# A change to a kernel

A Trainium2 kernel in raw Bass. Each change is traced through the code before it is run; then its result is given, and at the end why.

## The inputs

From the reference program:

~~~python
kernel_name = 'mk_macaron_d1_jaxref_r8_fdc081'
_drawn_inputs = setup_inputs
def setup_inputs(seed: int=0):
    np.random.seed(seed)
    _w = jnp.asarray
    def _L0_attn_setup():
        import jax, jax.numpy as jnp
        import numpy as np
        EMBED_DIM = 128
        NUM_HEADS = 16
        HEAD_DIM = EMBED_DIM // NUM_HEADS
        MASKED = True
        key = jax.random.key(seed)
        ks = jax.random.split(key, 9)
        B, S, E = (4, 256, EMBED_DIM)
        sc = 1.0 / np.sqrt(E)
        return {'x': jax.random.normal(ks[0], (B, S, E), jnp.float32), 'wq': jax.random.normal(ks[1], (E, E), jnp.float32) * sc, 'bq': jax.random.normal(ks[2], (E,), jnp.float32) * 0.02, 'wk': jax.random.normal(ks[3], (E, E), jnp.float32) * sc, 'bk': jax.random.normal(ks[4], (E,), jnp.float32) * 0.02, 'wv': jax.random.normal(ks[5], (E, E), jnp.float32) * sc, 'bv': jax.random.normal(ks[6], (E,), jnp.float32) * 0.02, 'wo': jax.random.normal(ks[7], (E, E), jnp.float32) * sc, 'bo': jax.random.normal(ks[8], (E,), jnp.float32) * 0.02}
    _L0_attn_in = _L0_attn_setup()
    def _L0_ffn_setup():
        import jax, jax.numpy as jnp
        import numpy as np
        N_EXP = 8
        TOP_K = 2
        CAPACITY_FACTOR = 1.25
        key = jax.random.key(seed)
        ks = jax.random.split(key, 5)
        B, T, D = (4, 128, 128)
        H = 4 * D
        E = N_EXP
        x = jax.random.normal(ks[0], (B, T, D), jnp.float32)
        gate_w = jax.random.normal(ks[1], (D, E), jnp.float32) * 0.02
        c_fc = jax.random.normal(ks[2], (E, D, H), jnp.float32) * 0.02
        fc_bias = jnp.zeros((E, 1, H), jnp.float32)
        c_proj = jax.random.normal(ks[3], (E, H, D), jnp.float32) * 0.02
        proj_bias = jnp.zeros((E, 1, D), jnp.float32)
        return dict(x=x, gate_w=gate_w, c_fc=c_fc, fc_bias=fc_bias, c_proj=c_proj, proj_bias=proj_bias)
    _L0_ffn_in = _L0_ffn_setup()
    _d = {'L0_attn_x': _L0_attn_in['x'], 'L0_attn_wq': _L0_attn_in['wq'], 'L0_attn_bq': _L0_attn_in['bq'], 'L0_attn_wk': _L0_attn_in['wk'], 'L0_attn_bk': _L0_attn_in['bk'], 'L0_attn_wv': _L0_attn_in['wv'], 'L0_attn_bv': _L0_attn_in['bv'], 'L0_attn_wo': _L0_attn_in['wo'], 'L0_attn_bo': _L0_attn_in['bo'], 'L0_ffn_gate_w': _L0_ffn_in['gate_w'], 'L0_ffn_c_fc': _L0_ffn_in['c_fc'], 'L0_ffn_fc_bias': _L0_ffn_in['fc_bias'], 'L0_ffn_c_proj': _L0_ffn_in['c_proj'], 'L0_ffn_proj_bias': _L0_ffn_in['proj_bias']}
    _x0 = _d['L0_attn_x']
    _d['L0_attn_x'] = jax.random.normal(jax.random.fold_in(jax.random.key(seed), 1), (4, 1024, 128), dtype=_x0.dtype)
    del _x0
    return _d
def setup_inputs(seed=0):
    import zlib
    import numpy as np
    out = dict(_drawn_inputs(seed))
    spreads = {'L0_ffn_fc_bias': (0.0, 0.452), 'L0_ffn_proj_bias': (0.0, 0.1)}
    factors = {'L0_attn_bq': 8.0, 'L0_attn_bk': 8.0, 'L0_attn_bo': 2.694}
    for name, (base, spread) in spreads.items():
        noise = np.random.default_rng([zlib.crc32(name.encode()), seed]).standard_normal(out[name].shape)
        drawn = base * np.exp(spread * noise) if base else spread * noise
        out[name] = jnp.asarray(drawn.astype(out[name].dtype))
    for name, factor in factors.items():
        out[name] = (out[name] * factor).astype(out[name].dtype)
    return out
~~~

## The kernel

This version passes the check below. Parts that the changes do not touch are left out, as marked.

~~~python
import concourse.bass as bass
from concourse import mybir
from contextlib import ExitStack
def macaron_block_kernel(nc, x, wq, bq, wk, bk, wv, bv, wo, bo, gate_w, c_fc, fc_bias, c_proj, proj_bias, out):
    f32, bf16, i32 = mybir.dt.float32, mybir.dt.bfloat16, mybir.dt.int32
    ALU, ACT, AX = mybir.AluOpType, mybir.ActivationFunctionType, mybir.AxisListType
    P = 128
    B, S, D = x.shape
    N = B * S
    E, _, F = c_fc.shape
    FB = F // P
    T = S // P
    NT = N // P
    NH, DH = 16, D // 16
    TOPK = 2
    CAP = int(1.25 * N * TOPK / E)
    CT = CAP // P
    EPS = 1e-5
    NEG = -3.0e38
    ROW = D + 4
    C_ID, C_P0, C_P1 = D, D + 1, D + 2
    SKIP = 1.0e6
    HS = 4
    NG = NH // HS
# ... lines 25 to 30 stand in the diff
    UNITS = [(1, k) for k in range(T)] + [(0, k) for k in range(T // 2)]
    NU = len(UNITS)
    UNITS_LAST = UNITS[T:] + UNITS[:T]
    def units_of(last):
        return UNITS_LAST if last else UNITS
    def second_from(last):
        return T // 2 if last else T
    def unit_queries(u, last=False):
        hf, kb = units_of(last)[u]
        q0 = max(hf * HALF, kb * P)
        return q0, (hf + 1) * HALF - q0
    MASKED = [u for u in range(NU) if UNITS[u][1] * P >= UNITS[u][0] * HALF]
    MASKED_LAST = [u for u in range(NU) if UNITS_LAST[u][1] * P >= UNITS_LAST[u][0] * HALF]
    def masked_of(last):
        return MASKED_LAST if last else MASKED
    HB = T // 2
    M_COLS = 10
    M_DIAG = 6
# ... lines 49 to 77 left out
    SLOT = {use: i % 3 for i, use in enumerate(RING)}
# ... lines 79 to 113 left out
    PRO = ["x_t0", "q0", "k0", "v0", "x_t1", "q1", "k1", "v1", ("max1", 0)]
    FIRST_USES, MID_USES, LAST_USES = bank_uses(True, False), bank_uses(False, False), bank_uses(False, True)
# ... lines 116 to 123 left out
    q_stack = nc.dram_tensor("q_stack", [B * NH * KS, S], bf16, kind="Internal").ap()
    k_stack = nc.dram_tensor("k_stack", [B * NH * KS, S], bf16, kind="Internal").ap()
    max_rows = nc.dram_tensor("max_rows", [2 * 3 * HS, HALF], bf16, kind="Internal").ap()
    whole = ExitStack()
    with whole:
# ... lines 129 to 132 left out
        def sem(name):
            return whole.enter_context(nc.semaphore(name))
        sb = maker(whole)
        two_banks = [whole.enter_context(nc.psum_tensor(f"banks{i}", [P, 2, 512], f32)) for i in range(4)]
        bank = [two_banks[i // 2][:, i % 2, :] for i in range(8)]
        ident = sb("ident", [P, P])
        identb = sb("identb", [P, P], bf16)
        before = sb("before", [P, P], bf16)
# ... lines 141 to 146 left out
        tok_id = sb("tok_id", [P, T])
        slot_of = sb("slot_of", [P, CT])
        sign = sb("sign", [P, T, TOPK])
        slot0 = sb("slot0", [P, T, TOPK])
        taken = sb("taken", [P, TOPK, E])
        firsts = sb("firsts", [P, E])
        seconds = sb("seconds", [P, E])
        total = sb("total", [P, E])
        is_first = sb("is_first", [P, E, CT])
        is_used = sb("is_used", [P, E, CT])
        window = sb("window", [P, E], i32)
        y_row = sb("y_row", [P, NT + T, TOPK], i32)
        y_w = sb("y_w", [P, NT, TOPK])
        e_base = sb("e_base", [P, E])
        iota_i = sb("iota_i", [P, 64], i32)
        iota_w = sb("iota_w", [P, P + E * CT], i32)
        wqT, wkT, wvT, woT = (sb(n, [P, P]) for n in ("wqT", "wkT", "wvT", "woT"))
        bq_c, bk_c = sb("bq_c", [P, 1]), sb("bk_c", [P, 1])
# ... lines 165 to 170 stand in the diff
        stat = sb("stat", [P, T, 6])
        mv = sb("mv", [P, T, 2])
        var_e = sb("var_e", [P, T])
        rstd = sb("rstd", [P, T])
        neg_mean = sb("neg_mean", [P, T])
        shift = sb("shift", [P, T])
        xT = sb("xT", [P, S])
        lg = sb("lg", [P, T, E])
        lg2 = sb("lg2", [P, T, E])
        eq = sb("eq", [P, T, E])
        cand = sb("cand", [P, T, E])
        top = sb("top", [P, T, TOPK])
        chosen = sb("chosen", [P, T, TOPK])
        hot = sb("hot", [P, T, TOPK, E], bf16)
        gap = sb("gap", [P, T])
        eg = sb("eg", [P, T])
        es = sb("es", [P, T])
        ranks = sb("ranks", [P, T, TOPK, E])
# ... lines 189 to 192 left out
        scattered = [sem("scattered")]
        rows_free = sem("rows_free")
        r_stat, r_rstd, r_shift, r_rows, r_hot, r_exp, r_idx, r_chain = (
            sem(n) for n in ("r_stat", "r_rstd", "r_shift", "r_rows", "r_hot", "r_exp", "r_idx", "r_chain"))
        passed = sem("passed")
# ... lines 198 to 211 left out
        class Steps:
            def __init__(self, eng, s, base, total):
                self.eng, self.s, self.base, self.total, self.k = eng, s, base, total, 0
            def __call__(self, ins):
                ins.then_inc(self.s, 1)
                self.k += 1
                self.eng.wait_ge(self.s, self.base + self.k)
# ... lines 219 to 226 left out
        def router_moments(dve, base):
            wait_apart(dve, r_chain, base + 1)
# ... lines 229 to 231 left out
            dve.wait_ge(r_chain, base + 2)
# ... lines 233 to 260 left out
        def router_top2(dve, lb, base, evac, evac_n):
            step = Steps(dve, r_chain, base, ROUTER_STEPS - 2)
# ... lines 263 to 267 left out
            def one_hot(l, k):
                wide = top[:, :, k:k + 1].broadcast_to([P, T, E])
# ... lines 270 to 272 left out
                return nc.vector.tensor_tensor(hot[:, :, k, :], place[:], chosen[:, :, k:k + 1].broadcast_to([P, T, E]),
# ... lines 274 to 276 left out
        def router_second(step):
            def one_hot(l, k):
                wide = top[:, :, k:k + 1].broadcast_to([P, T, E])
# ... lines 280 to 282 left out
                return nc.vector.tensor_tensor(hot[:, :, k, :], place[:], chosen[:, :, k:k + 1].broadcast_to([P, T, E]),
                                               ALU.is_equal)
            step(nc.vector.scalar_tensor_tensor(lg2[:], hot[:, :, 0, :], NEG, lg[:], ALU.mult, ALU.add))
# ... lines 286 to 301 left out
        def router_rank(rb, evac, step):
            W = TOPK * E
            tk = taken[:].rearrange("p k e -> p (k e)")
            step(nc.vector.tensor_tensor(ranks[:].rearrange("p t k e -> p t (k e)"),
                                         rb[:, 0:T * W].rearrange("p (t w) -> p t w", w=W),
                                         tk[:, None, :].broadcast_to([P, T, W]), ALU.add))
# ... lines 308 to 313 left out
        def router_places(step):
            nc.vector.tensor_scalar(over[:], rank[:], float(CAP), SKIP, ALU.is_ge, ALU.mult)
# ... lines 316 to 333 left out
        def router_windows(dve, s, at):
# ... lines 335 to 339 left out
            nc.vector.tensor_tensor(is_first[:], slot_of[:, None, :].broadcast_to([P, E, CT]),
                                    firsts[:, :, None].broadcast_to([P, E, CT]), ALU.is_lt).then_inc(s, 1)
            dve.wait_ge(s, at + 2)
            nc.vector.tensor_tensor(is_used[:], slot_of[:, None, :].broadcast_to([P, E, CT]),
                                    total[:, :, None].broadcast_to([P, E, CT]), ALU.is_lt).then_inc(s, 1)
# ... lines 345 to 349 left out
        def experts(tag, dest):
            rows_ld = [sem(f"rows_ld{tag}{i}") for i in range(2)]
            w_ld = [sem(f"w_ld{tag}{i}") for i in range(2)]
            t_full, t_evac, h_full, h_done, y_full, y_done, y_ready, added, e_chain = (
                sem(f"{n}{tag}") for n in ("t_full", "t_evac", "h_full", "h_done", "y_full", "y_done", "y_ready",
                                           "added", "e_chain"))
            with ExitStack() as part:
# ... lines 357 to 372 left out
                def _(sp):
# ... lines 374 to 378 left out
                    def load_weights(e, q):
# ... lines 380 to 384 left out
                        sp.dma_start(bpj[q][:], proj_bias.rearrange("e o d -> (e o) d")[bass.ds(e, 1), :]
                                     .broadcast_to([P, D])).then_inc(w_ld[q], 16)
# ... lines 387 to 444 left out
                def _(act):
                    def gelus(h, q):
                        e = 2 * h + q
                        for cc, (t0, n) in enumerate(CHUNKS):
# ... lines 449 to 459 left out
                def _(dve):
# ... lines 461 to 484 left out
                    def weighted(e, q, cc):
# ... lines 486 to 490 left out
                        nc.vector.tensor_tensor(y, y_bank[par][:, 0:n * P].rearrange("p (t d) -> p t d", d=D),
                                                bpj[q][:, None, :].broadcast_to([P, n, D]), ALU.add).then_inc(y_done, 1)
                        dve.wait_ge(y_done, c + 1)
                        nc.vector.tensor_tensor(y, y, pw[:, t0:t0 + n, None].broadcast_to([P, n, D]),
# ... lines 495 to 514 left out
                def _(pool):
                    def send(h, q):
                        e = 2 * h + q
                        wait_apart(pool, added, e * CT * 16)
                        for cc, (t0, n) in enumerate(CHUNKS):
                            wait_apart(pool, y_ready, NC * e + cc + 1)
                            for t in range(t0, t0 + n):
                                nc.gpsimd.indirect_dma_start(
                                    dest, bass.IndirectOffsetOnAxis(ap=ids[q][:, t:t + 1], axis=0), ys[q][:, t, :],
                                    None, bounds_check=N - 1, oob_is_err=False, compute_op=ALU.add).then_inc(added, 16)
                    pairs(nc.gpsimd, E // 2, send)
                    wait_apart(pool, added, E * CT * 16)
        U = NT // 2
        SLOTS = E * CT
        W = TOPK * E
        s_w, s_gate, s_zero = (sem(n) for n in ("s_w", "s_gate", "s_zero"))
        s_iota, s_const, s_cdve, s_wt = (sem(n) for n in ("s_iota", "s_const", "s_cdve", "s_wt"))
        x_ld = [sem(f"x_ld{i}") for i in range(B)]
        (x_stat, x_mom, x_pow, x_rstd, xt_full, xt_evac, lg_full, lg_done, hot_ok, gap_ok, exp_ok, rk_full, place_ok,
         a_eq, a_num, b_hot, table_full, slot_ok, d_chain) = (
            sem(n) for n in ("x_stat", "x_mom", "x_pow", "x_rstd", "xt_full", "xt_evac", "lg_full", "lg_done", "hot_ok",
                             "gap_ok", "exp_ok", "rk_full", "place_ok", "a_eq", "a_num", "b_hot", "table_full", "slot_ok",
                             "d_chain"))
        got = [[sem(f"got{i}{g}") for g in range(NC)] for i in range(2)]
# ... lines 539 to 545 stand in the diff
            sb1 = maker(part)
            wraw = sb1("wraw", [P, 4, P])
            braw = sb1("braw", [E * FB, P])
            xin = [sb1(f"xin{i}", [P, T, D]) for i in range(B)]
            xrow = [sb1(f"xrow{i}", [P, T, D]) for i in range(B)]
            xT1 = [sb1(f"xT1{i}", [P, S]) for i in range(2)]
            st1 = sb1("st1", [P, NT, 6])
            mv1 = sb1("mv1", [P, NT, 2])
            var1, rs1, nm1, sh1 = (sb1(n, [P, NT]) for n in ("var1", "rs1", "nm1", "sh1"))
            place1 = sb1("place1", [P, U, E])
            lgs, lgs2, eqs, cands = (sb1(n, [P, U, E]) for n in ("lgs", "lgs2", "eqs", "cands"))
            top1, chosen1, rank1, pos1 = (sb1(n, [P, NT, TOPK]) for n in ("top1", "chosen1", "rank1", "pos1"))
            hot1 = sb1("hot1", [P, NT, TOPK, E], bf16)
            gap1, eg1, es1, pr1, p21, fsel = (sb1(n, [P, NT]) for n in ("gap1", "eg1", "es1", "pr1", "p21", "fsel"))
            rks = sb1("rks", [P, U, W])
            fs1 = sb1("fs1", [P, NT, E])
            taken1 = [sb1(f"taken1{i}", [P, W]) for i in range(3)]
            over1 = sb1("over1", [P, U, TOPK])
# ... lines 564 to 591 left out
            def _(sp):
# ... lines 593 to 595 left out
                def load_weights(e):
# ... lines 597 to 600 left out
                    sp.dma_start(b_dn[q][:], proj_bias[e].broadcast_to([P, D])).then_inc(w1_ld[q], 16)
# ... lines 602 to 608 left out
                for e in range(E):
# ... lines 610 to 613 left out
                    for cc, (t0, n) in enumerate(CHUNKS):
# ... lines 615 to 624 left out
            def _(pool):
                nc.gpsimd.iota(iota_i[:, 0:CT], pattern=[[P, CT]], base=0, channel_multiplier=1)
                nc.gpsimd.iota(iota_i[:, 32:32 + T], pattern=[[P, T]], base=0, channel_multiplier=1)
                nc.gpsimd.iota(iota_i[:, 48:48 + E], pattern=[[-1, E]], base=E, channel_multiplier=0)
                nc.gpsimd.iota(iota_w[:, 0:P], pattern=[[1, P]], base=0, channel_multiplier=0)
                nc.gpsimd.iota(iota_w[:, P:P + SLOTS], pattern=[[1, SLOTS]], base=-SLOTS, channel_multiplier=0
                               ).then_inc(s_iota, 1)
                wait_apart(pool, s_cdve, 1)
                for tile_ in (ident, identb):
                    nc.gpsimd.affine_select(out=tile_[:], in_=tile_[:], compare_op=ALU.not_equal, fill=1.0, base=0,
                                            pattern=[[-1, P]], channel_multiplier=1).then_inc(s_const, 1)
                nc.gpsimd.affine_select(out=before[:], in_=before[:], compare_op=ALU.is_gt, fill=0.0, base=0,
                                        pattern=[[1, P]], channel_multiplier=-1).then_inc(s_const, 1)
                for b in range(B):
                    ts = slice(b * T, b * T + T)
                    pool.wait_ge(x_mom, b + 1)
                    nc.gpsimd.tensor_tensor(rs1[:, ts], var1[:, ts], half_neg[:], ALU.pow).then_inc(x_pow, 1)
                    pool.wait_ge(x_pow, b + 1)
# ... lines 643 to 648 stand in the diff
                    q = e % 2
                    wait(pool, tr_full, NC * (e - 1))
                    if e > 0:
                        pool.wait_ge(up_full, FB * (NC * (e - 1) + (2 if e == 1 else 1)))
                    for g, (t0, n) in enumerate(CHUNKS):
                        for t in range(t0, t0 + n):
                            nc.gpsimd.indirect_dma_start(
                                xe[q][:, t, :], None, xn_rows[:, :],
                                bass.IndirectOffsetOnAxis(ap=slot_tok[:, e * CT + t:e * CT + t + 1], axis=0),
                                bounds_check=N - 1, oob_is_err=False).then_inc(got[q][g], 16)
                for q in range(2):
                    for g, (t0, n) in enumerate(CHUNKS):
                        pool.wait_ge(got[q][g], 16 * n * E // 2)
            @block.vector
            def _(dve):
# ... lines 664 to 669 stand in the diff
                nc.vector.memset(taken1[0][:], 0.0)
                nc.vector.memset(zero[:], 0.0).then_inc(s_zero, 1)
                dve.wait_ge(s_const, 1)
                nc.vector.tensor_scalar(centre[:], ident[:], -1.0 / D, None, ALU.add).then_inc(gate_ok, 1)
                def stats(b):
                    dve.wait_ge(x_ld[b], 16)
                    for t in range(T):
                        i = nc.vector.bn_stats(st1[:, b * T + t, :], xin[b][:, t, :])
                    i.then_inc(x_stat, 1)
                    dve.wait_ge(x_stat, 2 * b + 1)
                    for t in range(T):
                        i = nc.vector.bn_aggr(mv1[:, b * T + t, :], st1[:, b * T + t, :])
                    i.then_inc(x_stat, 1)
                    dve.wait_ge(x_stat, 2 * b + 2)
                    ts = slice(b * T, b * T + T)
                    nc.vector.tensor_scalar(nm1[:, ts], mv1[:, ts, 0], -1.0, None, ALU.mult)
                    nc.vector.tensor_scalar(var1[:, ts], mv1[:, ts, 1], EPS, None, ALU.add).then_inc(x_mom, 1)
                for b in range(2):
# ... lines 688 to 698 left out
                nc.vector.tensor_copy(place[:], iota_i[:, None, 48:48 + E].broadcast_to([P, T, E]))
                nc.vector.tensor_copy(place1[:], iota_i[:, None, 48:48 + E].broadcast_to([P, U, E]))
# ... lines 701 to 709 left out
                def choose(c):
                    ts = slice(c * U, c * U + U)
# ... lines 712 to 716 left out
                    def one_hot(l, k):
                        step(nc.vector.tensor_tensor(eqs[:], l[:], top1[:, ts, k:k + 1].broadcast_to([P, U, E]),
# ... lines 719 to 721 left out
                        return nc.vector.tensor_tensor(hot1[:, ts, k, :], place1[:], chosen1[:, ts, k:k + 1]
                                                       .broadcast_to([P, U, E]), ALU.is_equal)
                    step(one_hot(lgs, 0))
                    step(nc.vector.scalar_tensor_tensor(lgs2[:], hot1[:, ts, 0, :], NEG, lgs[:], ALU.mult, ALU.add))
# ... lines 726 to 728 left out
                def rank(c):
                    ts = slice(c * U, c * U + U)
                    dve.wait_ge(rk_full, c + 1)
                    nc.vector.tensor_tensor(taken1[c + 1][:], taken1[c][:], rk_bank[c][:, U * W:U * W + W], ALU.add)
                    step(nc.vector.tensor_tensor(rks[:], rk_bank[c][:, 0:U * W].rearrange("p (t w) -> p t w", w=W),
                                                 taken1[c][:, None, :].broadcast_to([P, U, W]), ALU.add))
# ... lines 735 to 737 left out
                    nc.vector.tensor_scalar(over1[:], rank1[:, ts, :], float(CAP), SKIP, ALU.is_ge, ALU.mult)
# ... lines 739 to 747 left out
                def one_hots(c):
                    nc.vector.tensor_tensor(a_one[c][:], iota_high[:, None, None, :].broadcast_to([P, U, TOPK, SLOTS]),
                                            high_b[:, :, :, None].broadcast_to([P, U, TOPK, SLOTS]),
# ... lines 751 to 769 left out
                for n, w in enumerate((wqT, wkT, wvT, woT)):
# ... lines 771 to 773 left out
                step(nc.vector.tensor_tensor(is_first[:], slot_of[:, None, :].broadcast_to([P, E, CT]),
                                             firsts[:, :, None].broadcast_to([P, E, CT]), ALU.is_lt))
                dve.wait_ge(table_full, 2)
                wide = is_first[:].rearrange("p e t -> p (e t)")[:, None, :].broadcast_to([P, 2, SLOTS])
# ... lines 778 to 784 left out
                step(nc.vector.tensor_tensor(fs1[:], hot1[:, :, 1, :], firsts[:, None, :].broadcast_to([P, NT, E]), ALU.mult))
                step(nc.vector.tensor_reduce(fsel[:], fs1[:], AX.X, ALU.add))
                step(nc.vector.tensor_tensor(fsel[:], pos1[:, :, 1], fsel[:], ALU.is_ge))
# ... lines 788 to 807 left out
                def biased(e, q, use, cc):
# ... lines 809 to 813 left out
                    nc.vector.tensor_tensor(ye[q][:, t0:t0 + n, :], y_bank[(cc + NC * q) % 2][:, 0:n * P]
                                            .rearrange("p (t d) -> p t d", d=D),
                                            b_dn[q][:, None, :].broadcast_to([P, n, D]), ALU.add).then_inc(dn_done, 1)
# ... lines 817 to 835 left out
            def _(act):
                act.dma_start(gate[:], gate_w).then_inc(s_gate, 16)
                for n, w in enumerate((wq, wk, wv, wo)):
# ... lines 839 to 842 left out
                act.dma_start(bv_r[:], bv.rearrange("(o n) -> o n", o=1).broadcast_to([P, D])).then_inc(s_w, 16)
                act.dma_start(bo_r[:], bo.rearrange("(o n) -> o n", o=1).broadcast_to([P, D])).then_inc(s_w, 16)
# ... lines 845 to 856 left out
                act.wait_ge(gate_mm, 1)
                nc.scalar.copy(gate_c[:], bank[6][:, 424:424 + E]).then_inc(gate_ok, 1)
# ... lines 859 to 874 left out
                def gelus(h, q):
                    e = 2 * h + q
                    for cc, (t0, n) in enumerate(CHUNKS):
# ... lines 878 to 888 left out
            def _(pe):
# ... lines 890 to 898 left out
                def logits1(b):
                    if b == 0:
                        pe.wait_ge(gate_ok, 2)
# ... lines 902 to 927 left out
                pe.wait_ge(gate_ok, 1)
                nc.tensor.matmul(bank[6][:, 424:424 + E], centre[:], gate[:], start=True, stop=True).then_inc(gate_mm, 1)
# ... lines 930 to 997 left out
        m_full, m_done, s_full, e_done, masked, pv_done, o_done, c_full, c_evac, parts_ok, v_copied = (
            sem(n) for n in ("m_full", "m_done", "s_full", "e_done", "masked", "pv_done", "o_done", "c_full", "c_evac",
                             "parts_ok", "v_copied"))
        qa_ld = [sem(f"qa_ld{i}") for i in range(2)]
        qb_ld = [sem(f"qb_ld{i}") for i in range(2)]
        kp_ld = [sem(f"kp_ld{i}") for i in range(NG)]
        max_ld = [[sem(f"max_ld{hf}{i}") for i in range(2)] for hf in range(2)]
        max_st, x1_ld, x2_ld, x2_st, x2_bias, stack_st = (
            sem(n) for n in ("max_st", "x1_ld", "x2_ld", "x2_st", "x2_bias", "stack_st"))
        n_stat, n_rstd, n_done, n_chain, part_one, rest_ok, split_ok, cleared, p_chain, v_ones, ctx_chain, win2 = (
            sem(n) for n in ("n_stat", "n_rstd", "n_done", "n_chain", "part_one", "rest_ok", "split_ok", "cleared",
                             "p_chain", "v_ones", "ctx_chain", "win2"))
        half_ok, r_num, n_pow = (sem(n) for n in ("half_ok", "r_num", "n_pow"))
        l_mom, l_var, l_rstd, l_rows, l_hot, l_exp, l_idx = (
            sem(n) for n in ("l_mom", "l_var", "l_rstd", "l_rows", "l_hot", "l_exp", "l_idx"))
        l_chain = [sem(f"l_chain{i}") for i in range(2)]
        f_chain, f_var, f_rstd, f_norm, stack0_st = (sem(n) for n in ("f_chain", "f_var", "f_rstd", "f_norm", "stack0_st"))
        y_got = [sem(f"y_got{i}") for i in range(2)]
        y_scaled, y_first, x1_ok, x1_st, y_ix = (sem(n) for n in ("y_scaled", "y_first", "x1_ok", "x1_st", "y_ix"))
        with ExitStack() as part:
            sba = maker(part)
            qa = [sba(f"qa{i}", [P, HS // 2, S], bf16) for i in range(2)]
            qb = [sba(f"qb{i}", [P, HS // 2, S], bf16) for i in range(2)]
            kp = [sba(f"kp{i}", [P, HS // 2, S], bf16) for i in range(NG)]
            pt = [sba(f"pt{i}", [P, HS, 512]) for i in range(PTS)]
            v_all = sba("v_all", [P, B * T, NH, DH + 1])
            vs = [sba(f"vs{i}", [P, T, HS, VW]) for i in range(2)]
# ... lines 1025 to 1041 left out
            m_blk = [sba(f"m_blk{i}", [P, HS, HB, M_COLS]) for i in range(2)]
            m_of = [sba(f"m_of{i}", [P, HS, T // 2]) for i in range(2)]
            m_neg = sba("m_neg", [P, HS, T // 2])
            m_parts = [sba(f"m_parts{i}", [P, 3, HS, T // 2], bf16) for i in range(2)]
            MR = 3 * HS * T // 2
            m_rows = [sba(f"m_rows{i}", [MR, P], bf16) for i in range(2)]
            recip = sba("recip", [P, T // 2, HS])
            block = part.enter_context(nc.Block())
            ring, o_bank, c_bank = two_banks[0:3], bank[6], bank[7]
            m_bank = c_bank.bitcast(bf16)
            PRO_BANK = {name: bank[i] for i, name in enumerate(PRO[:8])}
            class Batch:
                def __init__(self, b, kind):
# ... lines 1055 to 1057 left out
                    if self.first:
                        base = len(PRO)
                    else:
                        base = len(PRO) + len(FIRST_USES) + (b - 1) * len(MID_USES)
                    self.at = {name: base + i for i, name in enumerate(uses)}
            pro_at = {name: i for i, name in enumerate(PRO)}
            tail_at = {name: TAIL_AT + i for i, name in enumerate(TAIL)}
# ... lines 1065 to 1079 left out
            STORES = 2 * (KS // DH) * 16
            @block.sync
            def _(sp):
                def load_stack(dst, stack, b, g, done):
                    src = stack[bass.ds(b * NH * KS + g * HS * KS, HS * KS), :].rearrange("(i s r) n -> s r i n", s=2, r=KS)
                    for s in range(2):
                        sp.dma_start(dst(s), src[s]).then_inc(done, 16)
                def load_q(dst, b, g, done):
                    load_stack(lambda s: dst[64 * s:64 * s + KS], q_stack, b, g, done)
                def load_k(b, g):
                    load_stack(lambda s: kp[g][64 * s:64 * s + KS], k_stack, b, g, kp_ld[g])
                def step(bt, g):
# ... lines 1092 to 1104 left out
                    if more:
                        wait_apart(sp, s_full, NS * n)
                        nb, ng = (b, g + 1) if g < NG - 1 else (b + 1, 0)
                        load_q(qb[1 - p], nb, ng, qb_ld[1 - p])
# ... lines 1109 to 1115 left out
                    if not (bt.final and g >= 2):
# ... lines 1117 to 1119 left out
                        load_q(qa[p], nb, ng, qa_ld[p])
# ... lines 1121 to 1126 left out
                def move(use, hf, b, g, k):
# ... lines 1128 to 1133 left out
                    for s in range(2):
                        src = max_rows[hf * 3 * HS:(hf + 1) * 3 * HS, :].rearrange("(c i s) n -> s c i n", c=3, s=2)[s]
                        dst = qb[par][64 * s + KS:64 * s + KS + 3]
                        sp.dma_start(dst[:, :, hf * HALF:(hf + 1) * HALF], src).then_inc(max_ld[hf][par], 16)
                def store_stacks(b):
                    wait_apart(sp, split_ok, 4 * (b + 1))
                    for stack, tiles, order in ((q_stack, parts[0], Q_PART), (k_stack, parts[1], K_PART)):
                        for c, j in enumerate(order):
                            dst = stack[bass.ds(b * NH * KS, NH * KS), :].rearrange("(h c d) n -> c h d n", h=NH, d=DH)[c]
                            sp.dma_start(dst, tiles[j][:]).then_inc(stack_st, 16)
                def store_first_stacks(h0, h1, done):
                    for j in range(3):
                        for which, stack, order in ((0, q_stack, Q_PART), (1, k_stack, K_PART)):
                            sp.wait_ge((part_one, rest_ok, split_ok)[j], 3 + which)
                            for c in range(len(order)):
                                if order[c] == j:
                                    dst = stack[0:NH * KS, :].rearrange("(h c d) n -> c h d n", h=NH, d=DH)[c]
# ... lines 1151 to 1159 left out
                store_first_stacks(0, HS, stack0_st)
                sp.wait_ge(stack0_st, STORES)
                wait_apart(sp, cleared, 2)
                load_q(qa[0], 0, 0, qa_ld[0])
                load_k(0, 0)
                load_q(qb[0], 0, 0, qb_ld[0])
                store_first_stacks(HS, NH, stack_st)
                wait_apart(sp, stack_st, STORES)
                load_q(qa[1], 0, 1, qa_ld[1])
# ... lines 1169 to 1177 left out
            def _(pe):
# ... lines 1179 to 1184 left out
                    else:
                        wait(pe, m_done, NM * (n + 1 if same else n) + k + 1)
                def score(par, g, n, u, pair):
                    last = n == NG * B - 1
                    hf, kb = units_of(last)[u]
                    q0, w = unit_queries(u, last)
                    for s in range(2):
                        rows_s = slice(64 * s, 64 * s + 64)
                        i = nc.tensor.matmul(ring[SLOT["score", 2 * u + pair]][:, s, 0:w],
                                             kp[g][rows_s, pair, kb * P:(kb + 1) * P],
                                             qb[par][rows_s, pair, q0:q0 + w], start=True, stop=True)
                    i.then_inc(s_full, 1)
                def maxima(g, b, m, slot):
                    par = g % 2
                    hf, pair, segs, _, _, diag = munits_of(is_last(b, g))[m]
                    if m == 0:
                        pe.wait_ge(qa_ld[par], LOADS * uses_of(b, g))
                        pe.wait_ge(kp_ld[g], LOADS * (b + 1))
# ... lines 1203 to 1209 stand in the diff
                                                 start=not diag or j == 0, stop=not diag)
# ... lines 1211 to 1218 stand in the diff
                def values(par, n, u):
                    last = n == NG * B - 1
                    hf, kb = units_of(last)[u]
                    q0, w = unit_queries(u, last)
                    turn_at = second_from(last)
                    if u in (0, turn_at):
                        wait(pe, o_done, 2 * n + u // turn_at)
                        if u == 0:
                            pe.wait_ge(v_copied, n + 1)
                    if u in masked_of(last):
                        pe.wait_ge(masked, len(MASKED) * n + masked_of(last).index(u) + 1)
                    else:
                        pe.wait_ge(e_done, NS * n + 2 * u + 2)
                    q = q0 - hf * HALF
                    for h in range(HS):
                        i = nc.tensor.matmul(o_bank[VW * h:VW * h + VW, q:q + w],
                                             vs[par][:, kb, h, :], pt[u % PTS][:, h, 0:w],
                                             start=u in (0, turn_at), stop=u in (turn_at - 1, NU - 1))
# ... lines 1237 to 1239 left out
                def max_rows_of(use, n, turn_no):
# ... lines 1241 to 1243 left out
                    nc.tensor.transpose(m_bank[0:MR, 0:P], m_parts[hf][:].rearrange("p c h t -> p (c h t)"),
                                        identb[:]).then_inc(c_full, 1)
                def turn(use, src, half, to=c_bank):
                    if to is c_bank:
                        bank_free(use)
                    for t in range(4):
                        i = nc.tensor.transpose(to[:, t * P:(t + 1) * P], src(4 * half + t), ident[:])
# ... lines 1251 to 1254 left out
                def project(use, w, half, to, ready):
                    bank_free(ready)
                    nc.tensor.matmul(to, w[:], xnT[:, half * 512:half * 512 + 512], start=True,
                                     stop=True).then_inc(c_full, 1)
                def by_token(use, srcT, w, half, to, ready):
                    bank_free(ready)
                    for t in range(4):
                        c = (4 * half + t) * P
                        i = nc.tensor.matmul(to[:, t * P:(t + 1) * P], srcT[:, c:c + P], w[:], start=True, stop=True)
                    i.then_inc(c_full, 1)
                def norm_task(at, name, b):
                    to = bank_of(at, name)
                    if name == "x_t0" and to is not c_bank:
                        pe.wait_ge(f_norm, 1)
                    elif name == "x_t0" or (name == "x_t1" and to is not c_bank):
                        pe.wait_ge(n_done, b + 1)
                    ready = at[name] if to is c_bank else at["x_t" + name[-1]] + 1
                    if name in ("x_t0", "x_t1"):
                        turn(at[name], lambda t: xn[:, t, :], int(name[-1]), to)
                    elif name[0] in "qk":
                        project(at[name], wqT if name[0] == "q" else wkT, int(name[-1]), to, ready)
                    else:
                        by_token(at[name], xnT, wvT, int(name[-1]), to, ready)
                def out_task(at, name, call):
                    to = bank_of(at, name)
                    if name in ("o_t0", "o_t1"):
                        turn(at[name], lambda t: ctx[:, t, :], int(name[-1]), to)
                    elif name in ("o_p0", "o_p1"):
                        by_token(at[name], ctxT, woT, int(name[-1]), to, at[name])
                    elif name in ("r_t0", "r_t1"):
                        if to is c_bank or name == "r_t0":
                            bank_free(at[name])
                        router_transpose(pe, call, 0, int(name[-1]), to, c_full)
                    elif name == "r_lg":
                        bank_free(at[name])
                        router_logits(pe, to, c_full)
                    else:
                        bank_free(at[name])
                        router_ranks(pe, call, to, c_full)
# ... lines 1294 to 1384 left out
            def _(act):
# ... lines 1386 to 1410 left out
                def second_part(use, which, half, slot):
                    s = slice(half * 512, half * 512 + 512)
                    act.wait_ge(c_evac, use + 1)
                    nc.scalar.copy(parts[which][1][:, s], rest[:, slot, :]).then_inc(rest_ok, 1)
# ... lines 1415 to 1434 left out
                def step(bt, g):
# ... lines 1436 to 1438 left out
                    for u in range(NU):
                        q0, w = unit_queries(u, is_last(b, g))
                        for pair in range(2):
# ... lines 1442 to 1444 left out
                            nc.scalar.activation(pt[u % PTS][:, 2 * pair:2 * pair + 2, 0:w],
                                                 ring[SLOT["score", 2 * u + pair]][:, :, 0:w], ACT.Exp,
# ... lines 1447 to 1484 left out
                def late_exp(half):
                    hs = slice(half * HB, half * HB + HB)
# ... lines 1487 to 1495 left out
            def _(dve):
                def reduce(n, m, slot):
                    last = n == NG * B - 1
                    hf, pair, segs, row, col, diag = munits_of(last)[m]
                    blocks = sum(k for _, _, k in segs)
                    heads = m_blk[hf][:, 2 * pair:2 * pair + 2]
                    if diag:
# ... lines 1503 to 1506 left out
                    nc.vector.tensor_reduce(dst, ring[slot][:, :, 0:blocks * P].rearrange("p s (j k) -> p s j k", k=P),
# ... lines 1508 to 1512 left out
                def context(use, n, g, hf):
                    dve.wait_ge(c_full, use + 1)
                    v = c_bank.rearrange("p (t h w) -> p t h w", t=4, h=HS)
                    nc.vector.reciprocal(recip[:], v[:, :, :, DH]).then_inc(ctx_chain, 1)
                    dve.wait_ge(ctx_chain, 2 * n + (1 if hf != (n == NG * B - 1) else 2))
                    nc.vector.tensor_tensor(
                        ctx[:, 4 * hf:4 * hf + 4, g * HS * DH:(g + 1) * HS * DH].rearrange("p t (h d) -> p t h d", h=HS),
                        v[:, :, :, 0:DH], recip[:, :, :, None].broadcast_to([P, 4, HS, DH]), ALU.mult).then_inc(c_evac, 1)
# ... lines 1521 to 1549 left out
                def first_sums(half):
                    chain, var_ok = (f_chain, f_var) if half == 0 else (n_chain, n_stat)
                    ts = slice(half * HB, half * HB + HB)
# ... lines 1553 to 1571 left out
                def third_part(which, half):
                    s = slice(half * 512, half * 512 + 512)
# ... lines 1574 to 1576 left out
                def remainder(use, b, which, half, src):
                    turn, slot = (2 * half + which, which) if b == 0 else (2 * which + half, half)
# ... lines 1579 to 1581 left out
                    nc.vector.scalar_tensor_tensor(rest[:, slot, :], src, (bq_c, bk_c)[which][:],
                                                   parts[which][0][:, half * 512:half * 512 + 512],
                                                   ALU.add, ALU.subtract).then_inc(c_evac, 1)
                def norm_task(at, name, b):
# ... lines 1586 to 1588 left out
                    elif name[0] == "v":
                        dve.wait_ge(c_full, at[name] + 1)
                        nc.vector.tensor_tensor(
                            v_all[:, bass.ds(b * T + 4 * half, 4), :, 0:DH],
                            bank_of(at, name).rearrange("p (t h d) -> p t h d", t=4, d=DH),
                            bv_r[:].rearrange("p (h d) -> p h d", d=DH)[:, None, :, :].broadcast_to([P, 4, NH, DH]),
# ... lines 1595 to 1661 left out
                def late_moments(half, use):
                    ts = slice(half * HB, half * HB + HB)
# ... lines 1664 to 1675 left out
                def late_norm(half):
                    ts = slice(half * HB, half * HB + HB)
# ... lines 1678 to 1687 left out
                def late_top2(half, step):
                    hs = slice(half * HB, half * HB + HB)
# ... lines 1690 to 1694 left out
                    def one_hot(l, k):
                        step(nc.vector.tensor_tensor(eq[:, hs], l[:, hs], top[:, hs, k:k + 1].broadcast_to([P, HB, E]),
# ... lines 1697 to 1699 left out
                        return nc.vector.tensor_tensor(hot[:, hs, k, :], place[:, hs],
                                                       chosen[:, hs, k:k + 1].broadcast_to([P, HB, E]), ALU.is_equal)
                    step(one_hot(lg, 0))
                    step(nc.vector.scalar_tensor_tensor(lg2[:, hs], hot[:, hs, 0, :], NEG, lg[:, hs], ALU.mult, ALU.add))
# ... lines 1704 to 1706 left out
                def late_rank(half, step):
                    hs = slice(half * HB, half * HB + HB)
# ... lines 1709 to 1715 left out
                    step(nc.vector.tensor_tensor(ranks[:, hs].rearrange("p t k e -> p t (k e)"),
                                                 c_bank[:, 0:HB * W2].rearrange("p (t w) -> p t w", w=W2),
                                                 tk[:, None, :].broadcast_to([P, HB, W2]), ALU.add))
                    nc.vector.tensor_tensor(tk, tk, c_bank[:, HB * W2:HB * W2 + W2], ALU.add).then_inc(c_evac, 1)
                    step(nc.vector.tensor_tensor(ranks[:, hs], ranks[:, hs], hot[:, hs], ALU.mult))
                    step(nc.vector.tensor_reduce(rank[:, hs], ranks[:, hs], AX.X, ALU.add))
                    nc.vector.tensor_scalar(over[:, hs], rank[:, hs], float(CAP), SKIP, ALU.is_ge, ALU.mult)
                    step(nc.vector.tensor_tensor(place_in[:, hs], rank[:, hs], sign[:, hs], ALU.mult))
                    step(nc.vector.scalar_tensor_tensor(place_in[:, hs], chosen[:, hs], -4.0 * CAP, place_in[:, hs], ALU.mult,
                                                        ALU.add))
                    step(nc.vector.tensor_tensor(place_in[:, hs], place_in[:, hs], over[:, hs], ALU.add))
                    dve.wait_ge(l_exp, half + 1)
                    step(nc.vector.tensor_scalar(es[:, hs], eg[:, hs], 1.0, None, ALU.add))
                    step(nc.vector.reciprocal(gap[:, hs], es[:, hs]))
                    nc.vector.tensor_copy(dst[:, :, C_P0], gap[:, hs])
                    nc.vector.tensor_tensor(dst[:, :, C_P1], gap[:, hs], eg[:, hs], ALU.mult)
                    nc.vector.tensor_tensor(late_ix[half][:].rearrange("p k t -> p t k"), place_in[:, hs], slot0[:, hs],
# ... lines 1733 to 1745 stand in the diff
                nc.vector.memset(v_all[:, :, :, DH], 1.0).then_inc(v_ones, 1)
                first_x1(0)
                first_sums(0)
                first_norm(0)
                norm_task(pro_at, "q0", 0)
                norm_task(pro_at, "k0", 0)
                first_x1(1)
                first_sums(1)
                third_part(0, 0)
                third_part(1, 0)
                norm_task(pro_at, "v0", 0)
                first_norm(1)
                norm_task(pro_at, "q1", 0)
                norm_task(pro_at, "k1", 0)
                third_part(0, 1)
                third_part(1, 1)
                norm_task(pro_at, "v1", 0)
# ... lines 1763 to 1778 left out
            def _(pool):
                PART_STEPS = 4
                def split_max(n, turn_no, k, used):
# ... lines 1782 to 1785 left out
                    base, c = PART_STEPS * k, [0]
                    def step(i):
                        c[0] += 1
                        i.then_inc(p_chain, 1)
                        wait_apart(pool, p_chain, base + c[0])
# ... lines 1791 to 1796 left out
                def third_part(b, which, half):
                    k = 4 * b + 2 * which + half
                    s = slice(half * 512, half * 512 + 512)
# ... lines 1800 to 1802 left out
                def copy_v(b, g, n, ready):
# ... lines 1804 to 1806 left out
                    nc.gpsimd.tensor_copy(vs[g % 2][:, :, :, 0:DH + 1],
                                          v_all[:, bass.ds(b * T, T), g * HS:(g + 1) * HS, :]).then_inc(v_copied, 1)
                def mask(n, u):
                    wait_apart(pool, e_done, NS * n + 2 * u + 2)
                    v = pt[u % PTS][:, :, 0:P]
                    nc.gpsimd.affine_select(out=v, in_=v, compare_op=ALU.is_ge, fill=0.0, base=0,
                                            pattern=[[0, HS], [1, P]], channel_multiplier=-1).then_inc(masked, 1)
# ... lines 1814 to 1825 left out
                def scale(b, half):
                    wait_apart(pool, y_got[half], 16 * TOPK * HB * (b + 1))
                    v = gy[:, half * HB:half * HB + HB]
                    nc.gpsimd.tensor_tensor(v, v, y_w[:, bass.ds(b * T + half * HB, HB), :, None]
                                            .broadcast_to([P, HB, TOPK, D]), ALU.mult).then_inc(y_scaled, 1)
                def add_x1(b, half):
                    s = slice(half * HB, half * HB + HB)
# ... lines 1833 to 1838 left out
                def bias_x2(b):
                    wait_apart(pool, x2_ld, 16 * (b + 1))
                    nc.gpsimd.tensor_tensor(x2[:], x2[:], bo_r[:, None, :].broadcast_to([P, T, D]), ALU.add).then_inc(x2_bias, 1)
                def late_rstd(half):
                    hs = slice(half * HB, half * HB + HB)
# ... lines 1844 to 1900 left out
                def first_rstd(half):
                    ts = slice(half * HB, half * HB + HB)
# ... lines 1903 to 1926 left out
def kernel(**inputs):
# ... lines 1928 to 1937 left out
    for i, (shape, dtype) in enumerate(_OUTS):
# ... lines 1939 to 1944 left out
~~~

## The check

Each version is built for the chip and then run in the instruction-level simulator with its race detector on. The run must end, and the outputs must be finite and agree with the reference within bounds. A version can fail by a data race, a semaphore race, a deadlock, NaN or inf, wrong values, a read of memory that it has not written, or a refusal by the build. The simulator fills memory that was never written with NaN and refuses most reads of bytes that still belong to an earlier tile.

## Change 1, to the kernel above

~~~diff
--- before.py
+++ after.py
@@ -25,6 +25,7 @@
     Q_PART = [0, 0, 0, 1, 1, 2]
     K_PART = [0, 1, 2, 0, 1, 0]
     KS = len(Q_PART) * DH
+    EDGE, STEP = KS + 4, 32
     HALF = S // 2
     SCALE = float(DH) ** -0.5
     VW = 32
@@ -165,6 +166,7 @@
         bv_r, bo_r = sb("bv_r", [P, P]), sb("bo_r", [P, P])
         bias_up = sb("bias_up", [P, E * FB])
         causal = sb("causal", [P, HS, P], bf16)
+        q_edge, k_edge = (sb(n, [P, P], bf16) for n in ("q_edge", "k_edge"))
         rows = [sb("rows", [P, T, ROW])]
         rows_l = sb("rows_l", [P, HB, ROW])
         late_ix = [sb(f"late_ix{i}", [P, TOPK, HB], i32) for i in range(2)]
@@ -539,7 +541,7 @@
         w1_ld = [sem(f"w1_ld{i}") for i in range(2)]
         y_st = [sem(f"y_st{i}") for i in range(2)]
         bucket_zero, xn_st = sem("bucket_zero"), sem("xn_st")
-        gate_mm, gate_ok = sem("gate_mm"), sem("gate_ok")
+        gate_mm, gate_ok, s_edge = sem("gate_mm"), sem("gate_ok"), sem("s_edge")
         tr_full, tr_evac, up_full, up_done, dn_full, dn_done, bias_ok = (
             sem(n) for n in ("tr_full", "tr_evac", "up_full", "up_done", "dn_full", "dn_done", "bias_ok"))
         with ExitStack() as part:
@@ -643,6 +645,18 @@
                     nc.gpsimd.tensor_tensor(sh1[:, ts], nm1[:, ts], rs1[:, ts], ALU.mult).then_inc(x_rstd, 1)
                 nc.gpsimd.affine_select(out=causal[:], in_=causal[:], compare_op=ALU.is_ge, fill=NEG, base=0,
                                         pattern=[[0, HS], [-1, P]], channel_multiplier=1).then_inc(s_const, 1)
+                for k, s in enumerate((slice(0, 64), slice(64, 128))):
+                    nc.gpsimd.affine_select(out=q_edge[s], in_=q_edge[s], compare_op=ALU.is_ge, fill=NEG, base=STEP * EDGE,
+                                            pattern=[[1, P]], channel_multiplier=-STEP).then_inc(s_edge, 1)
+                    nc.gpsimd.affine_select(out=k_edge[s], in_=k_edge[s], compare_op=ALU.is_ge, fill=0.0, base=STEP * EDGE,
+                                            pattern=[[1, P]], channel_multiplier=-STEP).then_inc(s_edge, 1)
+                    pool.wait_ge(s_edge, 4 * k + 2)
+                    nc.gpsimd.affine_select(out=k_edge[s], in_=k_edge[s], compare_op=ALU.is_ge, fill=0.0,
+                                            base=STEP - 1 - STEP * EDGE, pattern=[[-1, P]],
+                                            channel_multiplier=STEP).then_inc(s_edge, 1)
+                    pool.wait_ge(s_edge, 4 * k + 3)
+                    nc.gpsimd.affine_select(out=k_edge[s], in_=k_edge[s], compare_op=ALU.is_ge, fill=1.0, base=-EDGE,
+                                            pattern=[[0, P]], channel_multiplier=1).then_inc(s_edge, 1)
                 pool.wait_ge(slot_ok, 1)
                 pool.wait_ge(xn_st, 16 * B)
                 for e in range(E):
@@ -664,6 +678,8 @@
                 nc.vector.memset(ident[:], 0.0)
                 nc.vector.memset(identb[:], 0.0)
                 nc.vector.memset(before[:], 1.0)
+                nc.vector.memset(q_edge[:], 0.0)
+                nc.vector.memset(k_edge[:], 1.0)
                 nc.vector.memset(causal[:], 0.0).then_inc(s_cdve, 1)
                 nc.vector.memset(onesb[:], 1.0)
                 nc.vector.memset(half_neg[:], -0.5)
@@ -1203,7 +1219,7 @@
                     at = 0
                     for j, (qt, kb, blocks) in enumerate(segs):
                         for s in range(2):
-                            rows_s = slice(64 * s, 64 * s + 64)
+                            rows_s = slice(64 * s, 64 * s + (64 if diag else KS))
                             i = nc.tensor.matmul(ring[slot][:, s, at:at + blocks * P],
                                                  qa[par][rows_s, pair, qt * P:(qt + 1) * P],
                                                  kp[g][rows_s, pair, kb * P:(kb + blocks) * P],
@@ -1211,8 +1227,10 @@
                         at += blocks * P
                     if diag:
                         for s in range(2):
-                            i = nc.tensor.matmul(ring[slot][:, s, :], identb[:], causal[:].rearrange("p h k -> p (h k)"),
-                                                 start=False, stop=True)
+                            for j in range(0, P, STEP):
+                                to = ring[slot][:, s, :].rearrange("p (t k) -> p t k", k=P)[:, :, j:j + STEP]
+                                i = nc.tensor.matmul(to, identb[j:j + STEP, :], causal[j:j + STEP, :, j:j + STEP],
+                                                     start=False, stop=True)
                     i.then_inc(m_full, 1)
                 def uses_of(b, g):
                     return 2 * b + g // 2 + 1
@@ -1733,13 +1751,17 @@
                                             ALU.add).then_inc(l_idx, 1)
                 for t_ in m_blk:
                     nc.vector.memset(t_[:], NEG)
-                for t_ in qa + qb:
+                for t_ in qa:
+                    i = nc.vector.tensor_copy(t_[:].rearrange("p i (t q) -> p (i t) q", q=P),
+                                              q_edge[:, None, :].broadcast_to([P, HS // 2 * T, P]))
+                for t_ in qb:
                     i = nc.vector.memset(t_[:], 0.0)
                 i.then_inc(cleared, 1)
                 nc.vector.tensor_copy(tok_id[:], tok_id0[:])
                 nc.vector.memset(taken[:], 0.0)
                 for t_ in kp:
-                    i = nc.vector.memset(t_[:], 1.0)
+                    i = nc.vector.tensor_copy(t_[:].rearrange("p i (t k) -> p (i t) k", k=P),
+                                              k_edge[:, None, :].broadcast_to([P, HS // 2 * T, P]))
                 i.then_inc(cleared, 1)
                 for t_ in vs:
                     nc.vector.memset(t_[:], 0.0)
~~~

### Trace

1. Hunks in order.
 - Constants: `EDGE, STEP = KS + 4, 32`. `KS` is 6 × 8 = 48, so `EDGE` is 52.
 - Buffers `q_edge` and `k_edge`, [128,128] bf16, 256 bytes per partition each.
 - Semaphore `s_edge`.
 - Pool: four `affine_select` per 64-partition half, eight in all.
 - DVE: two memsets ahead of the one that raises `s_cdve`.
 - PE `maxima`: non-diagonal matmuls contract 48 rows instead of 64.
 - PE `maxima`: the one 128-row identity matmul per `s` becomes four 32-row matmuls at j = 0, 32, 64, 96.
 - DVE: `qa` is filled from `q_edge`, `kp` from `k_edge`; `qb` keeps its memset of 0.

2. Do the constant tiles have a writer before Pool edits them? `nc.vector.memset(q_edge[:], 0.0)` and `nc.vector.memset(k_edge[:], 1.0)` stand before `memset(causal[:], 0.0).then_inc(s_cdve, 1)` on the DVE queue, which is strict FIFO. Pool has `wait_apart(pool, s_cdve, 1)` before its first select. Covered.

3. `s_edge` counts. For k = 0: q raises it to 1, k to 2, `wait_ge(s_edge, 2)`, the second k select to 3, wait 3, the third to 4. For k = 1: 5 and 6, wait 6, then 7, wait 7, then 8. Each wait needs every increment issued so far, so no other set of increments can meet it. The three chained selects on `k_edge[s]` are thus ordered, and the `q_edge` select touches another tile.

4. What do the selects leave, counting p from the start of each half?
 - `q_edge` keeps 0 where 1664 + q − 32p ≥ 0. Rows up to 52 are all 0. Row 53 is NEG for q < 32, row 54 for q < 64, row 55 for q < 96, and rows 56 to 63 are NEG throughout.
 - `k_edge` after the first select is 1 where k ≥ 32(p − 52). After the second, also k ≤ 32(p − 52) + 31, so row 52 has ones in 0..31, row 53 in 32..63, row 54 in 64..95, row 55 in 96..127, and rows 56 to 63 are 0. The third puts 1.0 in rows below 52.
 
 No infinity arises: −3e38 is finite in bf16, and NEG × 0 is a zero.

5. Does the masked product still equal the old one? On a diagonal block, with query block a and key block c of 32, row 52 + c contributes NEG exactly when a < c. Blocks strictly above the diagonal get one NEG. The added matmul for j yields `causal[m, h, j + k]` for rows m in j..j+31 and 0 for other m, so only the four 32 × 32 diagonal squares get the triangular NEG. No element gets NEG twice, so no −6e38 overflow. The values agree with the old form.

6. Do the score matmuls suffer? They use `qb[par][rows_s, ...]` with all 64 rows. `qb` rows 48 to 50 carry the maxima from `move`, and 51 to 63 stay 0. `k_edge` rows 48 to 51 are 1, so the maxima are still added once, and rows 52 to 63 meet zeros. The loads write only `dst[64 * s:64 * s + KS]` and the same range of `kp`, so the edge rows of `qa` and `kp` survive every reload.
 
 Non-diagonal maxima stop at row 48, so the NEG rows stay out. Which units are diagonal is set in omitted lines, but the old code added `causal` to exactly the `diag` ones.

7. Copies into `qa`: [128, 2, 1024] viewed as (i t) q gives [128, 16, 128], and the source is broadcast to `HS // 2 * T` = 16. For `kp` likewise. Both are single-input bf16 SBUF copies, legal on VectorE. `cleared` is still raised by the last instruction of the `qb` loop and of the `kp` loop, on the same FIFO queue, so sync's `wait_apart(sp, cleared, 2)` still precedes loads. The last `s_edge` increment has no printed wait; the order from Pool to the DVE copies rests on the end of the first `nc.Block()`, whose handling is not printed. The old `causal` crossed the same boundary towards PE.

8. Operands of the new matmuls: stationary `identb[j:j + STEP, :]` is 32 rows × 128 columns, moving `causal[j:j + STEP, :, j:j + STEP]` is 32 × 4 × 32, and the output is [128, 4, 32] inside one bank. Both inputs start at the same partition, 0, 32, 64 or 96, and the Trainium skill's TensorE page lists those as the legal row positions. `start=False` accumulates where the earlier matmuls set the bits: the segment matmuls wrote all 512 columns in all four quadrants after the start at j = 0. By the bits alone, that adds correctly.

9. Which row tiles write which bank at once? In the segment loop, s = 0 takes rows 0–63 and writes `ring[slot][:, 0, ...]`; s = 1 takes rows 64–127 and writes `ring[slot][:, 1, ...]`. The two row tiles have separate banks, which is the needed split.
 
 Now the new loop, with s = 0:
 - j = 0: rows 0–31, bank 0 of the pair, columns 0–31 of each 128.
 - j = 32: rows 32–63, the same bank 0, columns 32–63.
 - j = 64: rows 64–95, the same bank.
 - j = 96: rows 96–127, the same bank.
 
 Then s = 1 repeats this in the other bank. Each matmul writes 128 partitions, so every quadrant is shared.

10. Does something order those four? They sit on one PE queue, with no wait between them; only the last `i` carries `then_inc(m_full, 1)`. Queue order is not enough here: the Trainium skill's PSUM page says different row tiles may not access one PSUM bank at the same time and that software must synchronise them, with error 1004 measured at four or more fp32 columns. The TensorE page says 32-row matmuls in distinct row groups run concurrently, starting about 4 ns apart. Each one streams 128 columns, so j = 0 and j = 32 overlap in bank 0.
 
 Disjoint columns do not help, because the collision is by bank × quadrant. The replaced matmul spanned all 128 rows as one tile, so this pairing did not exist before.

11. Remaining places: the final `m_full` increment sits on s = 1, j = 96, the last issued, and matmuls complete in program order, so the reader of `m_full` is served. Space grows by 512 bytes per partition; the total cannot be formed from the printed lines.

12. Weighing. The arithmetic, the semaphore counts and the buffer fills hold. The one fault is four different row tiles writing one PSUM bank back to back without a wait, first met at the first diagonal `maxima` unit. Its operands make it certain wherever row-tile conflicts are checked; if the detector took PE queue order as sufficient, the values would come out right and the version would pass. The forecast is a PSUM bank conflict, reported as a data race.

Verdict before the run: it fails with a data race (chance of passing: 32 in 100).

### Result

The version failed with a data race.

~~~text
RaceCondition: Serialization hazard (Pool instruction with Q7 core 0 reading SBUF partitions 64-79 then Pool instruction with Q7 core 4 reading SBUF partitions 64-79): the earlier instruction is Pool instruction #30 and engine Pool is only synchronized with Pool instructions through #29 when the current instruction issues; two Q7 cores both reading, or both writing, the same 16 SBUF partitions at the same time can corrupt data and hang the Pool engine (seen on trn2 hardware). Make the Pool engine wait for the earlier instruction's completion before it issues the current one.
Earlier instruction:
I-213 :  PL TensorScalarAffineSelect out=[dt.bfloat16@k_edge_set+8192:[[128, 64], [1, 128]]] in=[R[Pool_val_1065353216_214], dt.bfloat16@k_edge_set+8192:[[128, 64], [1, 128]]] base=-52 pattern=[[0, 128]] channel_multiplier=1 compare_op=AluOpType.is_ge fill_value=nan  update:S[s_edge]++1
Current instruction:
I-220 :  PL DMACopy out=[dt.float32@xe0_set:[[1280, 128], [1, 128]]] in=[dt.float32@xn_rows_set:[[128, 4096], [1, 128]], dt.int32@slot_tok_set:[[80, 128], [1, 1]], R[Pool_val_4095_218]] queue=qPoolDynamic mode=Copy oob_is_err=False cce_op=AluOpType.bypass single_packet=False ant_dge_precooked=False  update:S[got00]+=16
~~~

## Why change 1 failed

Another version passed the same check. Against the failing version:

~~~diff
--- before.py
+++ after.py
@@ -657,6 +657,7 @@
                     pool.wait_ge(s_edge, 4 * k + 3)
                     nc.gpsimd.affine_select(out=k_edge[s], in_=k_edge[s], compare_op=ALU.is_ge, fill=1.0, base=-EDGE,
                                             pattern=[[0, P]], channel_multiplier=1).then_inc(s_edge, 1)
+                    pool.wait_ge(s_edge, 4 * k + 4)
                 pool.wait_ge(slot_ok, 1)
                 pool.wait_ge(xn_st, 16 * B)
                 for e in range(E):
@@ -1228,8 +1229,8 @@
                     if diag:
                         for s in range(2):
                             for j in range(0, P, STEP):
-                                to = ring[slot][:, s, :].rearrange("p (t k) -> p t k", k=P)[:, :, j:j + STEP]
-                                i = nc.tensor.matmul(to, identb[j:j + STEP, :], causal[j:j + STEP, :, j:j + STEP],
+                                to = ring[slot][j:j + STEP, s, :].rearrange("p (t k) -> p t k", k=P)[:, :, j:j + STEP]
+                                i = nc.tensor.matmul(to, identb[j:j + STEP, j:j + STEP], causal[j:j + STEP, :, j:j + STEP],
                                                      start=False, stop=True)
                     i.then_inc(m_full, 1)
                 def uses_of(b, g):
~~~

The message names I-213, the third `affine_select` on `k_edge[s]` of the second half, `out=k_edge_set+8192:[[128, 64], [1, 128]]`. At 128 elements a partition, 8192 is partition 64. I-220 is a Pool `DMACopy`, the gather into `xe0`.

Settled rule: a Pool compute instruction's Q7 cores count from its operand's start partition, so core 0 serves partitions 64-79 in I-213; per the message, core 4 reads those partitions for I-220. Two cores both reading, or both writing, the same 16 partitions need the earlier instruction's completion first.

The loop waits at `4 * k + 2` and `4 * k + 3`, so for k = 1 at 6 and 7. The last select raises `s_edge` to 8, and Pool does not wait for 8 before I-220. `wait_ge(slot_ok, 1)` and `wait_ge(xn_st, 16 * B)` wait for other work. Hence "only synchronized with Pool instructions through #29".

The repair's `pool.wait_ge(s_edge, 4 * k + 4)` waits for 8 and cures it. For k = 0 it also waits for 4, before the k = 1 selects change the core-to-partition map.

A chip could be harmed: the message says corruption and a hang were seen on trn2, a settled fact here.

The second hunk puts the four matmuls' outputs in separate quadrants; the message does not mention them.

The trace in hindsight. The race was forecast, but by a wrong cause: step 10's PSUM collision is not what was reported. Step 3 came nearest. It counted `s_edge` to 8 and the last wait at 7, then asked only whether other increments could meet the waits and whether the chained selects were ordered among themselves. Step 7 saw "no printed wait" on the last increment and looked only at DVE, not at Pool's next instructions.

False: step 12, "The one fault is four different row tiles"; the missing wait for 8 is another. Also false there: that with PE queue order taken as sufficient "the version would pass"; the Pool hazard fails it either way.

Steps 9 and 10 stand by the PSUM page, though the message does not bear on them: four row tiles wrote one bank × quadrant. The passing version lacks it: `ring[slot][j:j + STEP, s, :]` gives each its own quadrant. Whether the checker would refuse it stays open. Step 7 rested on the unprinted block boundary.

To carry over. When Pool instructions that start at partition 64 are added, check that Pool waits for the last one's completion before its next instruction, including a DMA it issues, which may use another Q7 core on those partitions.
